# A change to a kernel

A Trainium2 kernel in raw Bass. Each change is traced through the code before it is run; then its result is given, and at the end why.

## The inputs

The reference program's inputs, by name, type and shape:

~~~text
x: float32 [32, 64, 256]
ctx_2048: float32 [32, 64, 256]
g_xattn: float32 [1]
g_ffn: float32 [1]
L0_ffn_router_weight: float32 [64, 256]
L0_ffn_gate_up_proj: float32 [64, 256, 256]
L0_ffn_down_proj: float32 [64, 256, 128]
~~~

## The kernel

This version passes the check below. Parts that the changes do not touch are left out, as marked.

~~~python
from contextlib import ExitStack
import concourse.bass as bass
from concourse import mybir
F32 = mybir.dt.float32
BF16 = mybir.dt.bfloat16
F32R = mybir.dt.float32r
I32 = mybir.dt.int32
U16 = mybir.dt.uint16
ALU = mybir.AluOpType
ACT = mybir.ActivationFunctionType
AX_X = mybir.AxisListType.X
P = 128
D = 256
B, S = 32, 64
TOK = B * S
N_HEAD = 8
HR = S // N_HEAD
TILES = TOK // P
# ... lines 19 to 22 left out
MT = D // P
SCALE = float(HR) ** -0.5
EPS = 1e-5
VC = HR + 1
VW = (HPT - 1) // 2 * 3 * VC + VC + 32
E = 64
I = 128
K8 = 8
CAP = TOK + P
MAIN = 320
ROWS_J = (P, P, MAIN - 2 * P)
NJ = len(ROWS_J)
DEST = D
ROW = DEST + E // 2
DUMMY = E * CAP
SLOTS = 8
WS = 4
# ... lines 40 to 51 stand in the diff
        self.b = b
    def tile(self, d):
        return self.b + d
    def slot(self, d):
        return (self.b + d) % PW
    def count(self, d, per_tile, extra):
        return (self.b + d) * per_tile + extra
    def slot_count(self, d, per_use, extra=0):
        return ((self.b + d) // PW + 1) * per_use + extra
    def row_slot(self, d):
        return (self.b + d) % XS
    def row_slot_count(self, d, per_use):
        return ((self.b + d) // XS + 1) * per_use
    def has(self, d):
        return 0 <= self.b + d < TILES
def need(eng, sem, value):
    if isinstance(value, int) and value <= 0:
        return
    eng.wait_ge(sem, value)
PARTS = 2
QK = PARTS * PARTS * HR
MAXR = 2 * QK
ROWS_K = MAXR + PARTS * GROUPS
def head(u, j):
    return 8 * (u // 4) + 4 * j + 2 * (u % 2) + u // 2 % 2
def group(u):
    return 4 * (u // 4) + 2 * (u % 2) + u // 2 % 2
AR = 6
def folds(t):
    return t % 3 == 2
def build(nc, x, keys, vals, g_attn, g_ffn, rwt, wexp, out, debug=None):
    with ExitStack() as ctx:
        def sb(name, shape, dt=F32):
            return ctx.enter_context(nc.sbuf_tensor(name, shape, dt))
        def sem(name):
# ... lines 87 to 93 stand in the diff
        QS = sb("QS", [P, PW, PARTS, D], F32R)
        KR = sb("KR", [P, PW, D])
        KS = sb("KS", [P, PW, PARTS, D], F32R)
        V = sb("V", [P, PW, MT, VW])
        PE_T = sb("PE_T", [P, EXP_RING, MT * D])
        MX = sb("MX", [P, 2, MT, GROUPS])
        MXR = sb("MXR", [P, 2, MT, ROWS_K], F32R)
        MXS = MXR[:, :, :, MAXR:].rearrange("p h r (a g) -> p h r a g", g=GROUPS)
        O2 = sb("O2", [P, 2 * D])
        RD = sb("RD", [P, MT * HPT])
        N = sb("N", [P, MT, HR, HPT])
        ST1 = sb("ST1", [P, PW, 6])
        MV1 = sb("MV1", [P, PW, 2])
        RS1 = sb("RS1", [P, PW, 2])
        ST2 = sb("ST2", [P, PW, 6])
        MV2 = sb("MV2", [P, PW, 2])
        RS2 = sb("RS2", [P, PW, 2])
        XN2 = sb("XN2", [P, XS, ROW])
        XT2 = sb("XT2", [P, PW, D])
        RW = sb("RW", [P, MT, E])
# ... lines 114 to 125 left out
        IDX = sb("IDX", [P, XS, K8], I32)
        TG = sb("TG", [P, 2])
        GIN = sb("GIN", [P, 2])
        IDENT = sb("IDENT", [P, P])
        UPPER = sb("UPPER", [P, P], BF16)
        ONES = sb("ONES", [P, P], BF16)
        ONESF = sb("ONESF", [E, P])
        NHALF = sb("NHALF", [P, 1])
        SELC = sb("SELC", [P, GROUPS])
        SILU0 = sb("SILU0", [P, 1])
        IOTI = sb("IOTI", [P, E], I32)
        BASE1 = sb("BASE1", [P, E])
        FILL = sb("FILL", [P, 2, ROW])
        ROWS8_I = sb("ROWS8_I", [P, TILES * K8], I32)
        ROWS8 = sb("ROWS8", [P, TILES * K8])
        BEFORE = sb("BEFORE", [P, TILES])
        PRM = sb("PRM", [P, TILES, E])
        GOES = sb("GOES", [P, TILES, E], U16)
# ... lines 144 to 150 stand in the diff
        EI_I = sb("EI_I", [E, 2], I32)
        EI = sb("EI", [E, 2])
        CNT = sb("CNT", [E, 8])
        CNI = sb("CNI", [E, 2], I32)
        NTB = sb("NTB", [E, 1], BF16)
        A1 = PE_T[0:E, 8, 0:NO]
        A2 = PE_T[0:E, 8, NO:2 * NO]
        RB = PE_T[0:E, 9, 0:NO]
        TB = PE_T[0:E, 10, 0:TAB_N]
        TABF = PE_T[0:1, 11, 0:TAB_N]
        TAB = PE_T[0:1, 10, 0:TAB_N].bitcast(I32)
        EXPS = PE_T.rearrange("p a b -> p (a b)")
        def exps(at, n, d):
            return EXPS[:, at:at + n * d].rearrange("p (n d) -> p n d", d=d)
        XET = exps(0, 2 * MT, MAIN).rearrange("p (b k) m -> p b k m", k=MT)
# ... lines 166 to 172 stand in the diff
        with ExitStack() as experts:
            XE = experts.enter_context(nc.sbuf_tensor("XE", [P, SLOTS, 2, ROW], F32))
            X3 = experts.enter_context(nc.sbuf_tensor("X3", [P, SLOTS // 2, ROW], F32))
            WP = experts.enter_context(nc.sbuf_tensor("WP", [P, WS, PARTS, WCOLS], F32R))
            XTP = experts.enter_context(nc.sbuf_tensor("XTP", [P, 2, PARTS, MT, 2 * MAIN], F32R))
            HP = experts.enter_context(nc.sbuf_tensor("HP", [P, 2, PARTS, MAIN], F32R))
            experts.enter_context(nc.sbuf_tensor("GAP", [P, P], F32))
            W = experts.enter_context(nc.sbuf_tensor("W", [P, SLOTS, WCOLS], F32))
        ACC = sb("ACC", [P, AR, K8, D])
        OT = sb("OT", [P, FS, D])
        FOLDS = [t for t in range(TILES) if folds(t)]
        DIAG = sb("DIAG", [P, len(FOLDS) * K8, P])
        def fold_ps(t):
            return SC[:, t // 3 % 2, 0, 0:D]
# ... lines 187 to 191 left out
        MISC_MAX4 = bass.AP(MISC_MAX.tensor, MISC_MAX.offset, [list(MISC_MAX.ap[0]), [0, GROUPS // 2], [1, D]])
# ... lines 193 to 200 left out
        XP = ST[:, 0:MT, :]
        GU = SC[:, :, :, 0:MAIN]
# ... lines 203 to 251 left out
        held = [sem(f"held_{n}") for n in ("sp", "dve", "pool", "act")]
# ... lines 253 to 256 left out
        indexed = sem("indexed")
        tab_pe = sem("tab_pe")
        tab_dve = sem("tab_dve")
        filled = sem("filled")
        w_in = [sem(f"w_in{n}") for n in range(SLOTS)]
        xe_in = [sem(f"xe_in{n}") for n in range(SLOTS)]
        x3_in = [sem(f"x3_in{n}") for n in range(SLOTS // 2)]
        xt_ps = sem("xt_ps")
        xt_high = sem("xt_high")
        xt_low = sem("xt_low")
        w_high = sem("w_high")
        w_low = sem("w_low")
        gu_ps = sem("gu_ps")
        silu_done = sem("silu_done")
        silu_table = sem("silu_table")
        h_done = sem("h_done")
        h_high = sem("h_high")
        h_low = sem("h_low")
# ... lines 275 to 281 stand in the diff
        o_xet = sem("o_xet")
        o_gu_ps = sem("o_gu_ps")
        o_silu = sem("o_silu")
        o_h = sem("o_h")
        o_y_ps = sem("o_y_ps")
        o_weighted = sem("o_weighted")
        o_added = sem("o_added")
        acc_in = [sem(f"acc_in{n}") for n in range(AR)]
        diag = sem("diag")
        folded = sem("folded")
        summed = sem("summed")
        added = sem("added")
        pair_out = [sem(f"pair_out{n}") for n in range(2)]
        fold_out = [sem(f"fold_out{n}") for n in range(2)]
        last_out = sem("last_out")
        SP_H, DVE_H, POOL_H, ACT_H = held
        def hold(eng, own, s, value):
            if isinstance(value, int):
                need(eng, s, value)
            else:
                eng.wait_ge(s, value)
                eng.sem_inc(own, 1)
        FILLS = E // 4 + 1
        TWO_FILLS = 5
        assert SLOTS % YS == 0 and SLOTS % 4 == 0
# ... lines 307 to 313 stand in the diff
            return slice(0, 2 * P + 2 * ROWS_J[2]) if n % 2 == 0 else slice(2 * P + 2 * ROWS_J[2], 2 * MAIN)
        def own(n):
            return slice(n % 2 * MAIN, (n % 2 + 1) * MAIN)
        def chunk(n, j):
            at = j * P if n % 2 == 0 else (j * P + ROWS_J[2]) % MAIN
            return slice(at, at + ROWS_J[j])
        def more(i, n):
            return not isinstance(i, int) or i * SLOTS + n < E
        UNITS = HPT // 2
        def strips(scr, s, j):
            return scr[s].rearrange("a c (p t m) -> (a c) p t m", p=2, t=2)[:, :, j, :]
        def q_strips(eng, s):
            for j in range(2):
                for c in range(2):
                    to = QK * j + QK // 2 * c
                    eng.dma_start(QC[to:to + QK // 2, s].bitcast(F32).rearrange("r (p g) d -> r p (g d)", p=2),
# ... lines 330 to 348 left out
        def _(sp):
# ... lines 350 to 355 left out
            sp.dma_start(GIN[:, 0:1], bass.AP(g_attn.tensor, 0, [[0, P], [1, 1]])).then_inc(gates_in, 16)
            sp.dma_start(GIN[:, 1:2], bass.AP(g_ffn.tensor, 0, [[0, P], [1, 1]])).then_inc(gates_in, 16)
# ... lines 358 to 371 left out
            def k_read(T, d):
# ... lines 373 to 375 left out
                for j in range(2):
                    for at, of, n in ((0, 0, 2 * HR), (2 * HR, HR, HR), (3 * HR, 0, HR)):
                        to = QK * j + at
                        sp.dma_start(KP[to:to + n, s].bitcast(F32)
# ... lines 380 to 391 left out
            def load_weights(i, n):
                e = i * SLOTS + n
                sp.dma_start(W[:, n, :], wexp[bass.ds(e, 1)].rearrange("a p c -> (a p) c")).then_inc(w_in[n], 16)
# ... lines 395 to 410 left out
                    k_write(T, 2)
                    q_write(T, 2)
            turns(turn)
            for n in range(SLOTS):
                load_weights(0, n)
            for n in range(PW):
                uses = 16 * len(range(n, TILES, PW))
                sp.wait_ge(kr_in[n], uses)
                sp.wait_ge(k_in[n], 6 * uses)
                sp.wait_ge(q_in[n], 4 * uses)
                sp.wait_ge(v_in[n], uses)
                sp.wait_ge(k_out[n], uses)
                sp.wait_ge(q_out[n], uses)
            sp.wait_ge(st_done, HPT * TILES)
# ... lines 425 to 439 stand in the diff
                load_others(n, at)
            sp.wait_ge(tab_dve, TAB_OPS)
            at0, at1 = places(0, 0), places(0, 1)
            for n in range(XS):
                sp.wait_ge(dispatched[n], 16 * K8 * len(range(n, TILES, XS)))
            sp.wait_ge(filled, 16 * FILLS)
            load_others(0, at0)
            load_others(1, at1)
            load_first(0, at0)
            load_first(1, at1)
            for n in range(2, SLOTS):
                load_rows(0, n)
            over = sp.value_load(TAB[0:1, TAB_N - 1:TAB_N], min_val=0, max_val=NO)
            with sp.Fori(1, E // SLOTS) as i:
                for n in range(SLOTS):
                    hold(sp, SP_H, y_weighted, (i * SLOTS + n - SLOTS) * NJ + NJ)
                    hold(sp, SP_H, indexed, (i * SLOTS + n - SLOTS) * 2 + 2)
                    load_weights(i, n)
# ... lines 458 to 465 stand in the diff
                    e = sp.value_load(TAB[0:1, bass.ds(i + NO, 1)], min_val=0, max_val=E - 1)
                    hold(sp, SP_H, o_free, i + 1)
                    sp.dma_start(XE[:, 0, 0, :], x_rows[bass.ds(r, P), :]).then_inc(o_loaded, 16)
                    sp.dma_start(W[:, 0, :], wexp[bass.ds(e, 1)].rearrange("a p c -> (a p) c")
                                 ).then_inc(o_loaded, 16)
                sp.wait_ge(o_added, 16 * NO)
            for t in range(TILES):
                of = t - AR
                if of >= 0 and folds(of):
                    sp.wait_ge(folded, of // 3 + 1)
                elif of >= 0:
                    sp.wait_ge(summed, 2 * K8 * (of // 3 + 1))
                sp.dma_start(ACC[:, t % AR].rearrange("p k d -> p (k d)"),
                             y_rows[t * P * K8:(t + 1) * P * K8, :].rearrange("(p k) d -> p (k d)", k=K8)
# ... lines 480 to 486 left out
        def _(pool):
# ... lines 488 to 492 left out
            nc.gpsimd.iota(IOTI[:, :], pattern=[[CAP, E]], base=1 + P, channel_multiplier=0).then_inc(pool_const, 1)
            nc.gpsimd.memset(FILL[:, :, :], 0.0).then_inc(pool_const, 1)
            nc.gpsimd.iota(ROWS8_I[:, :].rearrange("p (t k) -> p t k", k=K8), pattern=[[P * K8, TILES], [1, K8]], base=0,
                           channel_multiplier=K8).then_inc(pool_const, 1)
            nc.gpsimd.iota(NI_I[:, :], pattern=[[1, NO]], base=0, channel_multiplier=0).then_inc(pool_const, 1)
            nc.gpsimd.iota(EI_I[:, 0:1], pattern=[[1, 1]], base=0, channel_multiplier=1).then_inc(pool_const, 1)
            nc.gpsimd.iota(EI_I[:, 1:2], pattern=[[1, 1]], base=0, channel_multiplier=CAP).then_inc(pool_const, 1)
            pool.wait_ge(pool_const, 10)
            for n in range(2):
                nc.gpsimd.iota(FILL[:, n, DEST:ROW].bitcast(U16), pattern=[[0, E]], base=TOK * K8,
                               channel_multiplier=1).then_inc(pool_const, 1)
            nc.gpsimd.affine_select(out=IDENT[:, :], in_=IDENT[:, :], compare_op=ALU.not_equal, fill=1.0, base=0,
                                    pattern=[[-1, P]], channel_multiplier=1).then_inc(pool_const, 1)
            nc.gpsimd.affine_select(out=UPPER[:, :], in_=UPPER[:, :], compare_op=ALU.is_gt, fill=0.0, base=0,
                                    pattern=[[1, P]], channel_multiplier=-1).then_inc(pool_const, 1)
            nc.gpsimd.affine_select(out=SELC[:, :], in_=SELC[:, :], compare_op=ALU.not_equal, fill=1.0, base=-MAXR,
                                    pattern=[[-1, GROUPS]], channel_multiplier=1).then_inc(pool_const, 1)
            pool.wait_ge(pool_const, 16)
            nc.gpsimd.affine_select(out=SELC[:, :], in_=SELC[:, :], compare_op=ALU.not_equal, fill=1.0,
                                    base=-MAXR - GROUPS, pattern=[[-1, GROUPS]], channel_multiplier=1
                                    ).then_inc(pool_const, 1)
            pool.wait_ge(pool_const, 17)
            def fill(n):
                if n < E // 4:
# ... lines 517 to 523 stand in the diff
                nc.gpsimd.tensor_tensor(rs[:, s, 0:1], mv[:, s, 1:2], NHALF[:, :], ALU.pow).then_inc(done, 1)
                need(pool, done, T.count(d, 2, 1))
                nc.gpsimd.tensor_scalar(rs[:, s, 1:2], mv[:, s, 0:1], rs[:, s, 0:1], -1.0, ALU.mult, ALU.mult).then_inc(done, 1)
            def key_low(T, d):
                s = T.slot(d)
                if T.has(d - PW):
                    need(pool, k_out[s], T.slot_count(d - PW, 16))
                need(pool, k_high, T.count(d, 1, 1))
                nc.gpsimd.tensor_tensor(KS[:, s, 1], KR[:, s], KS[:, s, 0].bitcast(F32), ALU.subtract
                                        ).then_inc(k_low, 1)
            def fills(T, k):
                n = 2 * T.b + k if T.b < TWO_FILLS else T.b + TWO_FILLS
                if n < FILLS and (k == 0 or T.b < TWO_FILLS):
                    pool.wait_ge(scored, UNITS * T.b + 4 * k + 1)
                    fill(n)
            def keep(T):
                if T.has(-4):
                    need(pool, ranked, T.count(-4, 1, 1))
                    nc.gpsimd.tensor_copy(GOES[:, T.b - 4], XN2[:, T.row_slot(-4), DEST:ROW].bitcast(U16)).then_inc(kept, 1)
                    nc.gpsimd.tensor_tensor(PRM[:, T.b - 4], PR[:, T.slot(-4)], MASK[:, T.slot(-4)], ALU.mult).then_inc(kept, 1)
            def dispatch(T, a, b):
                if T.has(-4):
# ... lines 546 to 549 left out
                    for k in range(a, b):
                        if k in (2, 4, 6) and T.has(-1) and T.b < TILES - 1:
                            need(pool, st_done, T.count(-1, HPT, 4 + 2 * k))
                        pool.indirect_dma_start(x_rows, bass.IndirectOffsetOnAxis(ap=IDX[:, rows, k:k + 1], axis=0),
# ... lines 554 to 587 left out
            end(TILES - 1)
            pool.wait_ge(tab_dve, TAB_OPS)
            over = pool.value_load(TAB[0:1, TAB_N - 1:TAB_N], min_val=0, max_val=NO)
            def send(i, n):
                e = i * SLOTS + n
                hold(pool, POOL_H, indexed, e * 2 + 2)
                for j in range(2):
                    hold(pool, POOL_H, y_weighted, e * NJ + (j + 1))
                    if j and more(i, n + 4):
                        hold(pool, POOL_H, xt_high, e + 5)
                    pool.indirect_dma_start(
                        y_rows, bass.IndirectOffsetOnAxis(ap=IDXE[:, n % YS, j:j + 1], axis=0),
                        Y[:, n % YS, j, :], None, bounds_check=TOK * K8 - 1, oob_is_err=False).then_inc(sent[n % YS], 16)
                if n % 2:
                    hold(pool, POOL_H, y_weighted, e * NJ + NJ)
# ... lines 603 to 610 stand in the diff
                for n in range(SLOTS):
                    send(i, n)
            for n in range(SLOTS):
                send(E // SLOTS - 1, n)
            with pool.If(over > 0):
                pool.sem_inc(o_free, 1)
                with pool.Fori(0, NO) as i:
                    hold(pool, POOL_H, o_weighted, i * 2 + 2)
                    pool.indirect_dma_start(
                        y_rows, bass.IndirectOffsetOnAxis(ap=IDXO[:, :], axis=0),
                        Y[:, 0, 0, :], None, bounds_check=TOK * K8 - 1, oob_is_err=False).then_inc(o_added, 16)
                    hold(pool, POOL_H, o_added, i * 16 + 16)
                    pool.sem_inc(o_free, 1)
        @block.vector
        def _(dve):
# ... lines 626 to 628 left out
            def ln1_stats(T, d):
# ... lines 630 to 638 left out
                nc.vector.tensor_scalar(MV1[:, s, 1:2], MV1[:, s, 1:2], EPS, None, ALU.add).then_inc(ln1, 1)
# ... lines 640 to 646 left out
            def take_max(T, u):
                need(dve, scored, T.count(0, UNITS, u + 1))
                nc.vector.tensor_reduce(MX[:, u // 4].rearrange("p r (j g) -> p j r g", j=2)[:, :, :, group(u) % 4],
                                        SC[:, u % 2, :, :].rearrange("p j (r n) -> p j r n", r=MT),
                                        axis=AX_X, op=ALU.max, negate=True).then_inc(max_done, 1)
# ... lines 652 to 658 left out
            def residual(T):
                s = T.slot(-3)
                need(dve, *o_ready(T.b - 3))
                nc.vector.scalar_tensor_tensor(out=x_at(T, -3), in0=MISC_O if T.b - 3 < O_T else END_O, scalar=TG[:, 0:1], in1=x_at(T, -3),
                                               op0=ALU.mult, op1=ALU.add).then_inc(att, 1)
                need(dve, att, T.count(-3, 4, 1))
                nc.vector.bn_stats(ST2[:, s], x_at(T, -3)).then_inc(att, 1)
            def ln2(T):
# ... lines 667 to 670 left out
                nc.vector.tensor_scalar(MV2[:, s, 1:2], MV2[:, s, 1:2], EPS, None, ALU.add).then_inc(att, 1)
            def weigh(T):
# ... lines 673 to 676 left out
                for r in range(MT):
                    inv = RD[:, r * HPT:(r + 1) * HPT]
                    nc.vector.tensor_tensor(N[:, r].rearrange("p c (g b) -> p g b c", b=2), heads[:, r * GROUPS:(r + 1) * GROUPS, :, 0:HR],
                                            bass.AP(inv.tensor, inv.offset, [list(inv.ap[0]), [2, GROUPS], [1, 2], [0, HR]]),
                                            ALU.mult).then_inc(weighed, 1)
            def positions(T):
                s = T.slot(-4)
                need(dve, *pos_ready(T.b - 4))
                nc.vector.tensor_tensor(SL[:, s], pos_ps(T.b - 4), BASE1[:, :], ALU.add).then_inc(place, 1)
            def largest(T):
                s = T.slot(-3)
                need(dve, *logits_ready(T.b - 3))
                nc.vector.tensor_reduce(NM[:, s], e_ps(T.b - 3), axis=AX_X, op=ALU.max, negate=True).then_inc(route, 1)
            def indices_of(T):
                s = T.slot(-4)
                need(dve, place, T.count(-4, 4, 1))
                nc.vector.tensor_tensor(SLM[:, s], SL[:, s], MASK[:, s], ALU.mult).then_inc(place, 1)
# ... lines 694 to 696 left out
                nc.vector.tensor_scalar(IDX[:, T.row_slot(-4)], S8[:, s], -1.0, None, ALU.add).then_inc(place, 1)
            def route_rest(T):
# ... lines 699 to 704 left out
                nc.vector.tensor_scalar(PR[:, s], EX[:, s], RSE[:, s], None, ALU.mult).then_inc(route, 1)
# ... lines 706 to 709 left out
            def route_end(T):
                s = T.slot(-3)
                need(dve, route, T.count(-3, 7, 5))
                nc.vector.tensor_scalar(MASK[:, s], REST[:, s], 0.0, None, ALU.is_lt).then_inc(route, 1)
                need(dve, route, T.count(-3, 7, 6))
                nc.vector.tensor_tensor(SEEN[:, T.slot(-2)], SEEN[:, s], MASK[:, s], ALU.add).then_inc(route, 1)
                if T.has(-3 - XS):
                    need(dve, kept, T.count(-3 - XS, 2, 1))
                nc.vector.tensor_tensor_scan(XN2[:, T.row_slot(-3), DEST:ROW].bitcast(U16), ONES[:, 0:E], MASK[:, s],
                                             BEFORE[:, T.b - 3:T.b - 2], ALU.mult, ALU.add).then_inc(ranked, 1)
            FIRST_PICKS = 2 * (TILES * K8 // 2 - (E - 2 * SLOTS))
            def order_weight(t, at):
                if not (isinstance(at, int) and at == 0):
                    need(dve, picked, at)
                nc.vector.scalar_tensor_tensor(
                    out=PICK[:, :], in0=GOES[:, bass.ds(t, 1), :].rearrange("p a e -> p (a e)"),
                    scalar=ROWS8[:, bass.ds(at, 1)], in1=PRM[:, bass.ds(t, 1), :].rearrange("p a e -> p (a e)"),
                    op0=ALU.is_equal, op1=ALU.mult, accum_out=W8[:, bass.ds(at, 1)]).then_inc(picked, 1)
# ... lines 728 to 736 left out
            def constants():
# ... lines 738 to 740 left out
                nc.vector.tensor_copy(EI[:, :], EI_I[:, :]).then_inc(dve_const, 1)
                nc.vector.tensor_copy(ROWS8[:, :], ROWS8_I[:, :]).then_inc(dve_const, 1)
                dve.wait_ge(dve_const, 7)
                nc.vector.tensor_scalar(BEFORE[:, :], ROWS8[:, :].rearrange("p (t k) -> p t k", k=K8)[:, :, 0], -1.0, None, ALU.add
# ... lines 745 to 805 left out
            weigh(Turn(t + 3 + 2))
            placed(t + 2)
            attended(t + 3)
            chosen(t + 3)
            placed(t + 3)
            n_tab = [0]
            def tab(ins, last=False):
                n_tab[0] += 1
                ins.then_inc(tab_dve, 1)
                if not last:
                    dve.wait_ge(tab_dve, n_tab[0])
            dve.wait_ge(tab_pe, 1)
            tab(nc.vector.tensor_copy(CNT[:, 0:1], SC[0:E, 0, 0, 0:1]))
            tab(nc.vector.tensor_scalar(CNT[:, 7:8], CNT[:, 0:1], float(MAIN), None, ALU.max))
# ... lines 820 to 833 stand in the diff
            tab(nc.vector.tensor_scalar(TB[:, NO:2 * NO], A1[:, :], EI[:, 0:1], None, ALU.mult))
            tab(nc.vector.tensor_scalar(TB[:, 2 * NO:2 * NO + E], IDENT[0:E, 0:E], CNT[:, 0:1], None, ALU.mult))
            tab(nc.vector.tensor_copy(TB[:, 2 * NO + E:TAB_N], CNT[:, 1:2]))
            dve.wait_ge(tab_pe, 3)
            tab(nc.vector.tensor_copy(TABF[:, :], SC[0:1, 1, 0, 0:TAB_N]))
            tab(nc.vector.tensor_scalar(TABF[:, 0:NO], TABF[:, 0:NO], float(DUMMY), None, ALU.add))
            tab(nc.vector.tensor_copy(TAB[:, :], TABF[:, :]))
            assert n_tab[0] == TAB_OPS
            over = dve.value_load(TAB[0:1, TAB_N - 1:TAB_N], min_val=0, max_val=NO)
            def low_rows(i, n):
                e = i * SLOTS + n
                need(dve, xt_high, e + 1)
                at, q = turned(n), n // 2 % 2
                nc.vector.tensor_tensor(XTP[:, q, 1, :, at], XP[:, :, 0:at.stop - at.start], XTP[:, q, 0, :, at].bitcast(F32),
# ... lines 848 to 855 left out
            for at in range(FIRST_PICKS):
                if at % K8 == 0:
                    dve.wait_ge(kept, 2 * (at // K8) + 2)
                order_weight(at // K8, at)
            def hidden(i, n):
                e, b = i * SLOTS + n, n % 2
                need(dve, silu_done, e + 1)
                if not (isinstance(i, int) and e < 2):
                    need(dve, h_high, e - 1)
                nc.vector.tensor_tensor(HT[:, b, :], GU[:, b, 1, :], SG[:, b, :], ALU.mult).then_inc(h_done, 1)
            def low_hidden(i, n):
                e, b = i * SLOTS + n, n % 2
                need(dve, h_high, e + 1)
                nc.vector.tensor_tensor(HP[:, b, 1], HT[:, b, :], HP[:, b, 0].bitcast(F32), ALU.subtract
# ... lines 870 to 886 stand in the diff
            def expert_step(i, n):
                hidden(i, n)
                pick(i, n, 0)
                if more(i, n + 2):
                    low_rows(i, n + 2)
                low_hidden(i, n)
                pick(i, n, 1)
                if more(i, n + 2):
                    low_weights(i, n + 2)
                indices(i, n)
            for n in range(2):
                low_rows(0, n)
            for n in range(SLOTS):
                expert_step(0, n)
# ... lines 901 to 906 left out
            with dve.If(over > 0):
                with dve.Fori(0, NO) as i:
                    need(dve, o_silu, i + 1)
                    nc.vector.tensor_tensor(HT[:, 0, 0:P], GU[:, 0, 1, 0:P], SG[:, 0, 0:P], ALU.mult).then_inc(o_h, 1)
                    need(dve, o_y_ps, i + 1)
                    e = dve.value_load(TAB[0:1, bass.ds(i + NO, 1)], min_val=0, max_val=E - 1)
                    dest = XE[:, 0, 0, DEST:ROW].bitcast(U16)
                    nc.vector.tensor_copy(IDXO[:, :], dest[:, bass.ds(e, 1)]).then_inc(o_weighted, 1)
                    nc.vector.tensor_copy(Y[:, 0, 0, :], YP[0]).then_inc(o_weighted, 1)
            dve.wait_ge(picked, TILES * K8)
            nc.vector.tensor_scalar(W8[:, :], W8[:, :], TG[:, 1:2], None, ALU.mult).then_inc(gated, 1)
            dve.wait_ge(gated, 1)
            def weigh_row(a, k, to, before):
# ... lines 920 to 923 left out
                nc.vector.scalar_tensor_tensor(out=OT[:, to, :], in0=ACC[:, a % AR, k, :], scalar=W8[:, a * K8 + k:a * K8 + k + 1],
                                               in1=OT[:, to, :] if k else X[:, a, :], op0=ALU.mult, op1=ALU.add
# ... lines 926 to 931 left out
            def add_fold(m):
                need(dve, fold_out[m % 2], m // 2 * 16)
                need(dve, folded, m + 1)
                nc.vector.tensor_tensor(OT[:, 4 + m % 2, :], fold_ps(3 * m + 2), X[:, 3 * m + 2, :], ALU.add).then_inc(added, 1)
# ... lines 936 to 945 left out
        def _(act):
# ... lines 947 to 994 left out
            def exps(T, u):
                for j in range(2):
                    n = 2 * u + j
                    h = HPT * (T.b - 1) + n
                    if n % 4 == 0:
                        need(act, pv_done, T.count(-1, J, n // 4 - EXP_RING // 4 + 1))
                    need(act, st_done, T.count(-1, HPT, n + 1))
                    nc.scalar.activation(PE_T[:, h % EXP_RING, :], ST[:, j, :], ACT.Exp, scale=SCALE).then_inc(exp_done, 1)
# ... lines 1003 to 1011 left out
            def select(s):
                of = SELC[MAXR:P, :]
                return (KP[MAXR:P, s].rearrange("r (p g) d -> r p g d", p=2),
                        bass.AP(of.tensor, of.offset, [list(of.ap[0]), [0, 2], [1, GROUPS], [0, D]]))
# ... lines 1016 to 1020 left out
            def turn(T):
                for u in range(UNITS):
                    if T.has(-1):
                        exps(T, u)
# ... lines 1025 to 1048 left out
            exps(T, 0)
            turned_sums(Turn(t + 2 + 2))
            normalise2(Turn(t + 1 + 3))
            exps(T, 1)
            put_max(T, -1, 1)
            copy_xt(Turn(t + 1 + 3))
            exps(T, 2)
            exps(T, 3)
            shares(Turn(t + 1 + 3))
            exps(T, 4)
            exps(T, 5)
            normalise2(Turn(t + 2 + 3))
            exps(T, 6)
            copy_xt(Turn(t + 2 + 3))
            exps(T, 7)
# ... lines 1064 to 1068 left out
            def high_rows(i, n):
                e, b = i * SLOTS + n, n % 2
                if not (isinstance(i, int) and e < 4):
# ... lines 1072 to 1075 left out
            def high_weights(i, n):
                e, w = i * SLOTS + n, n % WS
                if not (isinstance(i, int) and e < WS):
                    need(act, y_ps, e - WS + 1)
                need(act, w_in[n % SLOTS], (i + n // SLOTS) * 16 + 16)
                nc.scalar.copy(WP[:, w, 0], W[:, n % SLOTS, :]).then_inc(w_high, 1)
            def gate(i, n):
                e, b = i * SLOTS + n, n % 2
                if not (isinstance(i, int) and e < 2):
                    need(act, h_done, e - 1)
                need(act, gu_ps, e + 1)
                nc.scalar.activation(SG[:, b, :], GU[:, b, 0, :], ACT.Silu).then_inc(silu_done, 1)
            def high_hidden(i, n):
                e, b = i * SLOTS + n, n % 2
                if not (isinstance(i, int) and e < 2):
                    need(act, y_ps, e - 1)
                need(act, h_done, e + 1)
                nc.scalar.copy(HP[:, b, 0], HT[:, b, :]).then_inc(h_high, 1)
            def weighted(i, n):
# ... lines 1095 to 1104 stand in the diff
                if more(i, n + 2):
                    high_rows(i, n + 2)
                high_hidden(i, n)
                if more(i, n + 2):
                    high_weights(i, n + 2)
                if not (isinstance(i, int) and i == 0 and n == 0):
                    weighted(i, n - 1)
            nc.scalar.activation(SILU0[:, :], NHALF[:, :], ACT.Silu).then_inc(silu_table, 1)
            act.wait_ge(st_done, HPT * TILES)
            for n in range(2):
                high_weights(0, n)
            act.wait_ge(tab_dve, TAB_OPS)
            over = act.value_load(TAB[0:1, TAB_N - 1:TAB_N], min_val=0, max_val=NO)
            for n in range(2):
                high_rows(0, n)
# ... lines 1120 to 1127 left out
            with act.If(over > 0):
                with act.Fori(0, NO) as i:
# ... lines 1130 to 1133 left out
                act.wait_ge(o_added, 16 * NO)
# ... lines 1135 to 1139 left out
            def store(at, n, to, done):
                act.dma_start(out[at * P:(at + n) * P, :].rearrange("(a p) d -> p a d", p=P), OT[:, to:to + n, :]).then_inc(done, 16)
# ... lines 1142 to 1153 left out
        def _(pe):
            pe.wait_ge(pool_const, 17)
            def first_scores(T, u):
                s0 = T.slot(0)
                if T.has(0):
# ... lines 1159 to 1162 left out
                    for r in range(MT):
# ... lines 1164 to 1169 left out
            def second_scores(T, u):
                s1 = T.slot(-1)
                if T.has(-1):
# ... lines 1173 to 1181 left out
                    for j in range(2):
                        need(pe, exp_done, T.count(-1, HPT, 2 * u + j - 1))
                        for r in range(MT):
# ... lines 1185 to 1187 left out
            def sums(T, d, k):
# ... lines 1189 to 1194 left out
                for r in range(MT):
                    for u in (2 * k, 2 * k + 1):
                        for j in range(2):
                            n, g, h = head(u, j), 2 * j + u % 2, HPT * (T.b + d) + 2 * u + j
                            at = n // 2 * 3 * VC + b * VC
                            mm = nc.tensor.matmul(OX[32 * g:32 * g + 32, p * D:(p + 1) * D], V[:, s, r, at:at + 32],
                                                  PE_T[:, h % EXP_RING, r * D:(r + 1) * D],
                                                  start=(r == 0 and b == 0), stop=(r == 1 and b == 1))
                mm.then_inc(pv_done, 1)
            def turn_sums(T):
                need(pe, o_copied, T.count(-2, 1, 1))
                for r in range(MT):
# ... lines 1207 to 1210 left out
            def max_rows(T, h):
                for r in range(MT):
                    mm = nc.tensor.transpose(MISC[0:ROWS_K, r * P:(r + 1) * P], MXR[:, h, r].bitcast(F32), IDENT[:, :])
                return mm
            def logits(T):
                s, to = T.slot(-3), e_ps(T.b - 3)
                for k in range(MT):
                    mm = nc.tensor.matmul(to, XT2[:, s, k * P:(k + 1) * P], RW[:, k, :], start=(k == 0), stop=(k == MT - 1))
                return mm
            def before_it(T):
                s, to = T.slot(-3), pos_ps(T.b - 3)
                need(pe, route, T.count(-3, 7, 7))
                nc.tensor.matmul(to, UPPER[:, :], MASK[:, s], start=True, stop=False)
                return nc.tensor.matmul(to, ONES[:, :], SEEN[:, s], start=False, stop=True)
            def turned_rows(T, to):
                need(pe, norm2, T.count(-3, 1, 1))
                for k in range(MT):
                    mm = nc.tensor.transpose(to[:, k * P:(k + 1) * P], XN2[:, T.row_slot(-3), k * P:(k + 1) * P], IDENT[:, :])
                return mm
            def outputs(T, to):
                need(pe, weighed, T.count(-2, 2, 2))
                for r in range(MT):
                    mm = nc.tensor.transpose(to[:, r * P:(r + 1) * P], N[:, r].rearrange("p c n -> p (c n)"), IDENT[:, :])
# ... lines 1234 to 1321 left out
            sums(T, -1, 1)
            second_scores(T, 7)
            end_logits_of(t + 2)
            sums(T, -1, 2)
            sums(Turn(t + 3 + 2), -2, 3)
            turn_sums(Turn(t + 3 + 2))
            end_before(t + 2)
            end_outputs(t + 3)
            end_rows(t + 3)
            end_logits_of(t + 3)
            end_before(t + 3)
            last = TILES % PW
            pe.wait_ge(dve_const, 8)
            pe.wait_ge(route, 7 * TILES)
# ... lines 1336 to 1342 stand in the diff
            nc.tensor.matmul(SC[0:1, 1, 0, 0:TAB_N], ONESF[:, 0:1], TB[:, :], start=True, stop=True
                             ).then_inc(tab_pe, 1)
            pe.wait_ge(tab_dve, TAB_OPS)
# ... lines 1346 to 1352 stand in the diff
                    need(pe, xt_low, e)
                for k in range(MT):
                    for j in range(2):
                        mm = nc.tensor.transpose(XP[:, k, j * P:(j + 1) * P], XE[:, s, j, k * P:(k + 1) * P], IDENT[:, :])
                    if n % 2 == 0:
                        mm = nc.tensor.transpose(XP[:, k, 2 * P:3 * P], X3[:, s // 2, k * P:(k + 1) * P], IDENT[:, :])
                mm.then_inc(xt_ps, 1)
            def gate_up(i, n):
                e, b = i * SLOTS + n, n % 2
                need(pe, xt_low, e + 1)
                need(pe, w_low, e + 1)
                if not (isinstance(i, int) and e < 2):
                    need(pe, h_done, e - 1)
                for c in range(2):
                    steps = [(k, a) for k in range(MT) for a in PRODUCTS]
# ... lines 1368 to 1372 left out
            def down(i, n):
                e, b = i * SLOTS + n, n % 2
                need(pe, h_low, e + 1)
                if not (isinstance(i, int) and e < 1):
                    need(pe, y_weighted, e * NJ)
                for j in range(NJ):
                    for at, (ha, wa) in enumerate(PRODUCTS):
                        mm = nc.tensor.matmul(YP[j][0:ROWS_J[j]], HP[:, b, ha, chunk(n, j)], WP[:, n % WS, wa, 4 * I:],
                                              start=(at == 0), stop=(at == len(PRODUCTS) - 1))
                mm.then_inc(y_ps, 1)
            def expert_step(i, n):
# ... lines 1384 to 1386 left out
                if not (isinstance(i, int) and i == 0 and n == 0):
# ... lines 1388 to 1398 left out
            with pe.If(over > 0):
                with pe.Fori(0, NO) as i:
                    need(pe, o_loaded, i * 32 + 32)
                    for k in range(MT):
                        mm = nc.tensor.transpose(XP[:, k, 0:P], XE[:, 0, 0, k * P:(k + 1) * P], IDENT[:, :])
                    mm.then_inc(o_xt_ps, 1)
                    need(pe, o_xet, i + 1)
                    for c in range(2):
                        for k in range(MT):
                            mm = nc.tensor.matmul(GU[:, 0, c, 0:P], W[:, 0, k * 2 * I + c * I:k * 2 * I + (c + 1) * I],
                                                  XET[:, 0, k, 0:P], start=(k == 0), stop=(k == MT - 1))
# ... lines 1410 to 1423 left out
def kernel(x, ctx_2048, g_xattn, g_ffn, L0_ffn_router_weight, L0_ffn_gate_up_proj, L0_ffn_down_proj):
# ... lines 1425 to 1430 left out
    rows = tiles(x).reshape(TOK, D)
    keys = tiles(ctx_2048)
    vals = np.zeros((TILES, P, MT, VW), f)
    ctx_t = np.ascontiguousarray(ctx_2048).reshape(TILES, HPT, HR, MT, P).transpose(0, 4, 3, 1, 2)
    heads = np.ones((TILES, P, MT, HPT, VC), f)
    heads[..., :HR] = ctx_t
    pairs = vals[..., :HPT // 2 * 3 * VC].reshape(TILES, P, MT, HPT // 2, 3, VC)
    pairs[..., 0::2, :] = heads.reshape(TILES, P, MT, HPT // 2, 2, VC)
    vals[..., :HPT // 2 * 3 * VC] = pairs.reshape(TILES, P, MT, HPT // 2 * 3 * VC)
    gu = np.ascontiguousarray(L0_ffn_gate_up_proj).reshape(E, 2 * I, MT, P).transpose(0, 3, 2, 1).reshape(E, P, 4 * I)
    dn = np.ascontiguousarray(L0_ffn_down_proj).transpose(0, 2, 1)
    arrays = {
# ... lines 1443 to 1448 left out
        "experts_dram": np.ascontiguousarray(np.concatenate([gu, dn], axis=2)),
    }
    nc = bacc.Bacc("TRN2", target_bir_lowering=False, num_devices=1)
    aps = [nc.dram_tensor(n, a.shape, F32, kind="ExternalInput").ap() for n, a in arrays.items()]
    out = nc.dram_tensor("out_dram", (TOK, D), F32, kind="ExternalOutput").ap()
# ... lines 1454 to 1457 left out
~~~

## The check

Each version is built for the chip and then run in the instruction-level simulator with its race detector on. The run must end, and the outputs must be finite and agree with the reference within bounds. A version can fail by a data race, a semaphore race, a deadlock, NaN or inf, wrong values, a read of memory that it has not written, or a refusal by the build. The simulator fills memory that was never written with NaN and refuses most reads of bytes that still belong to an earlier tile.

## Change 1, to the kernel above

~~~diff
--- before.py
+++ after.py
@@ -40,12 +40,12 @@
 PRODUCTS = ((0, 0), (0, 1), (1, 0))
 FS = 7
 YS = 4
-NO = max(k * (min(TOK, TOK * K8 // k) - MAIN + P - 1) // P for k in range(1, E + 1) if TOK * K8 // k > MAIN)
+NO = max(k * (min(TOK, TOK * K8 // k) - MAIN + P - 1) // P + E - k for k in range(1, E + 1) if TOK * K8 // k > MAIN)
 WCOLS = 2 * 2 * I + D
 EXP_RING = 12
 PW = 3
 XS = 4
-TAB_OPS = 21
+TAB_OPS = 25
 TAB_N = 2 * NO + E + 1
 class Turn:
     def __init__(self, b):
@@ -87,7 +87,7 @@
             return ctx.enter_context(nc.semaphore(name))
         q_scr = nc.dram_tensor("q_scr", [PW, PARTS, HR, HPT * D], F32, kind="Internal").ap()
         k_scr = nc.dram_tensor("k_scr", [PW, PARTS, HR, HPT * D], F32, kind="Internal").ap()
-        x_rows = nc.dram_tensor("x_rows", [DUMMY + P, ROW], F32, kind="Internal").ap()
+        x_rows = nc.dram_tensor("x_rows", [DUMMY + 2 * P, ROW], F32, kind="Internal").ap()
         y_rows = nc.dram_tensor("y_rows", [TOK * K8 + P, D], F32, kind="Internal").ap()
         X = sb("X", [P, TILES, D])
         XN = sb("XN", [P, PW, D])
@@ -144,7 +144,7 @@
         W8 = sb("W8", [P, TILES * K8])
         PICK = sb("PICK", [P, E])
         IDXE = sb("IDXE", [P, YS, 2], I32)
-        IDX3 = sb("IDX3", [P, 2, 1], I32)
+        IDX3 = sb("IDX3", [P, SLOTS // 2, 1], I32)
         IDXO = sb("IDXO", [P, 1], I32)
         NI_I = sb("NI_I", [E, NO], I32)
         NI = sb("NI", [E, NO])
@@ -166,7 +166,7 @@
         SG = exps(2 * MT * MAIN, 2, MAIN)
         HT = exps(2 * MT * MAIN + 2 * MAIN, 2, MAIN)
         Y = exps(2 * MT * MAIN + 4 * MAIN, 2 * YS, D).rearrange("p (b j) d -> p b j d", j=2)
-        Y3 = exps(2 * MT * MAIN + 4 * MAIN + 2 * YS * D, 2, D)
+        Y3 = exps(2 * MT * MAIN + 4 * MAIN + 2 * YS * D, SLOTS // 2, D)
         with ExitStack() as attention:
             QC = attention.enter_context(nc.sbuf_tensor("QC", [P, PW, GROUPS, D], F32R))
             KP = attention.enter_context(nc.sbuf_tensor("KP", [P, PW, HPT, D], F32R))
@@ -275,7 +275,7 @@
         y_ps = sem("y_ps")
         y_weighted = sem("y_weighted")
         sent = [sem(f"sent{n}") for n in range(YS)]
-        sent3 = [sem(f"sent3{n}") for n in range(2)]
+        sent3 = [sem(f"sent3{n}") for n in range(SLOTS // 2)]
         o_free = sem("o_free")
         o_loaded = sem("o_loaded")
         o_xt_ps = sem("o_xt_ps")
@@ -307,7 +307,7 @@
         def sent_up_to(i, n):
             return sent[n % YS], (i * (SLOTS // YS) + (n // YS + 1)) * 32
         def sent3_up_to(i, n):
-            return sent3[n // 2 % 2], (i * (SLOTS // 4) + (n // 4 + 1)) * 16
+            return sent3[n // 2 % (SLOTS // 2)], (i + n // SLOTS + 1) * 16
         def half(n):
             return slice(n % 2 * ROWS_J[2], (n % 2 + 1) * ROWS_J[2])
         def turned(n):
@@ -425,15 +425,15 @@
             def places(i, n):
                 e = i * SLOTS + n
                 count = sp.value_load(TAB[0:1, bass.ds(e + 2 * NO, 1)], min_val=0, max_val=TOK)
-                def row(behind):
-                    at = e * CAP + (count - behind) * (count > behind) if behind else e * CAP + count
-                    return sp.snap(at).with_bounds(min_val=0, max_val=DUMMY - P)
-                return [row(behind) for behind in (0, P, P + ROWS_J[2])]
+                last = DUMMY + (count + (e * CAP - P - DUMMY)) * (count > P - 1)
+                others = e * CAP + (count - P - ROWS_J[2]) * (count > P + ROWS_J[2])
+                return (sp.snap(last).with_bounds(min_val=0, max_val=DUMMY),
+                        sp.snap(others).with_bounds(min_val=0, max_val=DUMMY - P))
             def load_first(n, at):
-                for j in range(2):
-                    sp.dma_start(XE[:, n, j, :], x_rows[bass.ds(at[j], P), :]).then_inc(xe_in[n], 16)
+                sp.dma_start(XE[:, n].rearrange("p j d -> p (j d)"),
+                             x_rows[bass.ds(at[0], 2 * P), :].rearrange("(p j) d -> p (j d)", j=2)).then_inc(xe_in[n], 16)
             def load_others(n, at):
-                sp.dma_start(X3[half(n), n // 2, :], x_rows[bass.ds(at[2], ROWS_J[2]), :]).then_inc(x3_in[n // 2], 16)
+                sp.dma_start(X3[half(n), n // 2, :], x_rows[bass.ds(at[1], ROWS_J[2]), :]).then_inc(x3_in[n // 2], 16)
             def load_rows(i, n):
                 at = places(i, n)
                 load_first(n, at)
@@ -458,8 +458,8 @@
                     load_rows(i, n)
             for n in range(YS):
                 sp.wait_ge(sent[n], 32 * E // YS)
-            for n in range(2):
-                sp.wait_ge(sent3[n], 16 * E // 4)
+            for n in range(SLOTS // 2):
+                sp.wait_ge(sent3[n], 16 * E // SLOTS)
             with sp.If(over > 0):
                 with sp.Fori(0, NO) as i:
                     r = sp.value_load(TAB[0:1, bass.ds(i, 1)], min_val=0, max_val=DUMMY)
@@ -517,7 +517,8 @@
                     to = bass.AP(x_rows.tensor, 4 * n * CAP * ROW, [[2 * ROW, P // 2], [CAP * ROW, 4], [1, 2 * ROW]])
                     of = bass.AP(FILL[:, :, :].tensor, 0, [[2 * ROW, P // 2], [0, 4], [1, 2 * ROW]])
                     return pool.dma_start(to, of).then_inc(filled, 16)
-                return pool.dma_start(x_rows[DUMMY:DUMMY + P, :], FILL[:, 0, :]).then_inc(filled, 16)
+                return pool.dma_start(x_rows[DUMMY:DUMMY + 2 * P, :].rearrange("(p j) d -> p (j d)", j=2),
+                                      FILL[:, :, :].rearrange("p j d -> p (j d)")).then_inc(filled, 16)
             def deviation(T, d, mv, rs, ready, per_tile, done):
                 s = T.slot(d)
                 need(pool, ready, T.count(d, per_tile, per_tile))
@@ -603,8 +604,8 @@
                     if more(i, n + 4):
                         hold(pool, POOL_H, w_high, e + 5)
                     pool.indirect_dma_start(
-                        y_rows, bass.IndirectOffsetOnAxis(ap=IDX3[:, n // 2 % 2, :], axis=0),
-                        Y3[:, n // 2 % 2, :], None, bounds_check=TOK * K8 - 1, oob_is_err=False).then_inc(sent3[n // 2 % 2], 16)
+                        y_rows, bass.IndirectOffsetOnAxis(ap=IDX3[:, n // 2, :], axis=0),
+                        Y3[:, n // 2, :], None, bounds_check=TOK * K8 - 1, oob_is_err=False).then_inc(sent3[n // 2], 16)
             for n in range(SLOTS):
                 send(0, n)
             with pool.Fori(1, E // SLOTS - 1) as i:
@@ -820,14 +821,18 @@
             tab(nc.vector.tensor_scalar(CNI[:, 0:1], CNT[:, 7:8], float(P - 1 - MAIN), None, ALU.add))
             tab(nc.vector.tensor_scalar(CNI[:, 1:2], CNI[:, 0:1], 7, None, ALU.arith_shift_right))
             tab(nc.vector.tensor_copy(CNT[:, 1:2], CNI[:, 1:2]))
-            tab(nc.vector.tensor_copy(NTB[:, :], CNI[:, 1:2]))
+            tab(nc.vector.tensor_scalar(CNT[:, 5:6], CNT[:, 0:1], float(P), None, ALU.is_lt))
+            tab(nc.vector.tensor_scalar(CNT[:, 6:7], CNT[:, 0:1], 0.0, CNT[:, 5:6], ALU.is_gt, ALU.mult))
+            tab(nc.vector.tensor_tensor(CNT[:, 1:2], CNT[:, 1:2], CNT[:, 6:7], ALU.add))
+            tab(nc.vector.tensor_copy(NTB[:, :], CNT[:, 1:2]))
+            tab(nc.vector.tensor_scalar(CNT[:, 5:6], CNT[:, 5:6], float(MAIN), None, ALU.mult))
+            tab(nc.vector.tensor_scalar(CNT[:, 4:5], CNT[:, 0:1], EI[:, 1:2], CNT[:, 5:6], ALU.add, ALU.add))
             dve.wait_ge(tab_pe, 2)
             tab(nc.vector.tensor_copy(CNT[:, 2:3], SC[0:E, 0, 1, 0:1]))
             tab(nc.vector.tensor_tensor(CNT[:, 3:4], CNT[:, 2:3], CNT[:, 1:2], ALU.add))
             tab(nc.vector.tensor_scalar(A1[:, :], NI[:, :], CNT[:, 2:3], None, ALU.is_ge))
             tab(nc.vector.tensor_scalar(A2[:, :], NI[:, :], CNT[:, 3:4], None, ALU.is_lt))
             tab(nc.vector.tensor_tensor(A1[:, :], A1[:, :], A2[:, :], ALU.mult))
-            tab(nc.vector.tensor_tensor(CNT[:, 4:5], CNT[:, 0:1], EI[:, 1:2], ALU.add))
             tab(nc.vector.tensor_scalar(RB[:, :], NI[:, :], CNT[:, 2:3], float(-P), ALU.subtract, ALU.mult))
             tab(nc.vector.tensor_scalar(RB[:, :], RB[:, :], CNT[:, 4:5], float(-MAIN - DUMMY), ALU.add, ALU.add))
             tab(nc.vector.tensor_tensor(TB[:, 0:NO], RB[:, :], A1[:, :], ALU.mult))
@@ -870,17 +875,17 @@
                                         ).then_inc(h_low, 1)
             def indices(i, n):
                 e, s = i * SLOTS + n, n % SLOTS
-                need(dve, xe_in[s], i * 32 + 32)
+                need(dve, xe_in[s], i * 16 + 16)
                 need(dve, x3_in[s // 2], i * 32 + 32)
                 if not (isinstance(i, int) and e < YS):
                     need(dve, *sent_up_to(i, n - YS))
                 dest = XE[:, s, :, DEST:ROW].bitcast(U16)
                 nc.vector.tensor_copy(IDXE[:, n % YS, :], dest[:, 0:2, bass.ds(e, 1)]
                                       .rearrange("p j a -> p (j a)")).then_inc(indexed, 1)
-                if not (isinstance(i, int) and e < 4):
-                    need(dve, *sent3_up_to(i, n - 4))
+                if not (isinstance(i, int) and e < SLOTS):
+                    need(dve, *sent3_up_to(i, n - SLOTS))
                 dest = X3[half(n), s // 2, DEST:ROW].bitcast(U16)
-                nc.vector.tensor_copy(IDX3[half(n), n // 2 % 2, :], dest[:, bass.ds(e, 1)]).then_inc(indexed, 1)
+                nc.vector.tensor_copy(IDX3[half(n), n // 2, :], dest[:, bass.ds(e, 1)]).then_inc(indexed, 1)
             def pick(i, n, a):
                 if not isinstance(i, int):
                     order_weight(i * 2 + (FIRST_PICKS - 2 * SLOTS) // K8 + n // 4, i * (2 * SLOTS) + FIRST_PICKS - 2 * SLOTS + n * 2 + a)
@@ -1095,10 +1100,12 @@
                 e, b = i * SLOTS + n, n % 2
                 need(act, y_ps, e + 1)
                 for j in range(NJ):
-                    if not (isinstance(i, int) and e < 4):
-                        need(act, *(sent_up_to(i, n - YS) if j < 2 else sent3_up_to(i, n - 4)))
+                    if j < 2 and not (isinstance(i, int) and e < YS):
+                        need(act, *sent_up_to(i, n - YS))
+                    if j == 2 and not (isinstance(i, int) and e < SLOTS):
+                        need(act, *sent3_up_to(i, n - SLOTS))
                     r = slice(0, P) if j < 2 else half(n)
-                    to = Y[:, n % YS, j, :] if j < 2 else Y3[r, n // 2 % 2, :]
+                    to = Y[:, n % YS, j, :] if j < 2 else Y3[r, n % SLOTS // 2, :]
                     nc.scalar.copy(to, YP[j][0:ROWS_J[j]]).then_inc(y_weighted, 1)
             def expert_step(i, n):
                 gate(i, n)
@@ -1336,7 +1343,7 @@
             pe.wait_ge(place, 4 * TILES)
             nc.tensor.matmul(SC[0:E, 0, 0, 0:1], SEEN[:, last], ONES[:, 0:1], start=True, stop=True
                              ).then_inc(tab_pe, 1)
-            pe.wait_ge(tab_dve, 6)
+            pe.wait_ge(tab_dve, 9)
             nc.tensor.matmul(SC[0:E, 0, 1, 0:1], UPPER[0:E, 0:E], NTB[:, :], start=True, stop=True
                              ).then_inc(tab_pe, 1)
             pe.wait_ge(tab_dve, TAB_OPS - 3)
@@ -1346,7 +1353,7 @@
             over = pe.value_load(TAB[0:1, TAB_N - 1:TAB_N], min_val=0, max_val=NO)
             def rows_t(i, n):
                 e, s = i * SLOTS + n, n % SLOTS
-                need(pe, xe_in[s], (i + n // SLOTS) * 32 + 32)
+                need(pe, xe_in[s], (i + n // SLOTS) * 16 + 16)
                 if n % 2 == 0:
                     need(pe, x3_in[s // 2], (i + n // SLOTS) * 32 + 32)
                 if not (isinstance(i, int) and e < 1):
~~~

### Trace

1. Hunks in order.
 - Constants: `NO` gains `+ E - k`, `TAB_OPS` goes from 21 to 25, and `TAB_N` follows `NO`.
 - `x_rows` gains P rows.
 - `IDX3` and `Y3` go from 2 slots to `SLOTS // 2` = 4, and `sent3` to 4 semaphores with a new `sent3_up_to`.
 - `places` returns two starts, and `load_first` is one DMA of 2P rows, so `xe_in` counts 16 per use.
 - SP's tail waits on four `sent3`.
 - The last `fill` writes 2P dummy rows.
 - Pool's third send uses slot `n // 2`.
 - The table arithmetic on `CNT`, `NTB` gains operations.
 - `indices` and `weighted` use the new slots and waits.
 - PE waits `tab_dve` 9 and `xe_in` 16.

2. `NO`. The maximum is at k = 8: 8*(2048-320+127)//128 = 115, plus 56, giving 171. `TAB_N` = 342 + 65 = 407. `A2` ends at 342 and `TB` at 407, inside a `PE_T` slot of `MT * D` = 512 floats. The matmul into `SC[0:1, 1, 0, 0:TAB_N]` writes 407 fp32, under the 512 of one bank as the Trainium skill's PSUM page gives it; the declaration of `SC` is left out. `NI` and `NI_I` grow 224 bytes each; the SBUF total cannot be formed here.

3. `TAB_OPS`. In order: two copies/max, `CNI` twice, `CNT1`, `CNT5`, `CNT6`, `CNT1`, `NTB` make 9, matching `pe.wait_ge(tab_dve, 9)`. `CNT5` and `CNT4` make 11; `CNT2`, `CNT3`, `A1`, `A2`, `A1`, `RB`, `RB`, `TB` make 19; three more `TB` writes make 22 = `TAB_OPS - 3`; three `TABF`/`TAB` writes make 25. The count agrees. The pointer scalars `EI[:, 1:2]` and `CNT[:, 5:6]` are both fp32, so they have the same dtype, as the skill's VectorE page requires of a pair. Each operation waits on the one before through `tab`.

4. `places`. With count >= 128, `last` = e*CAP + count - 128, and 256 rows reach e*CAP + count + 127, the last token's row since tokens start at e*CAP + P. With count = 128 it starts at e*CAP, in the filled rows. With count < 128 it is `DUMMY`, and rows `DUMMY..DUMMY+255` are written by the wider fill. Are the small experts' tokens lost? `CNT6` adds one overflow tile, and `CNT4` gains MAIN, so the overflow row is e*CAP + count, whose 128 rows hold every token. `others` is unchanged. The pairing of row 2p+j with partition p, half j is the same in `XE[:, s, j, ...]` for data and destination, so scattering follows it.

5. `xe_in`: one DMA adds 16 per use; DVE waits `i * 16 + 16` and PE `(i + n // SLOTS) * 16 + 16`. These agree.

6. `sent3`. Slot n//2 is sent once per trip, at odd n. `sent3_up_to(1, -8)` gives slot -4 % 4 = 0 and (1 - 1 + 1)*16 = 16; `sent3_up_to(1, -7)` gives the same pair. On the last trip, i = 7, it is 112, and the tail waits 16*64//8 = 128. The ring is sound in its counts.

7. `Y3`'s bytes. `EXPS` is `PE_T` flattened to 12*512 = 6144 floats. `XET` is 0..1280, `SG` 1280..1920, `HT` 1920..2560, `Y` 2560..4608. `Y3` starts at 4608; it formerly ended at 5120 and now ends at 4608 + 4*256 = 5632. It stays inside 6144, but what else lives at 5120..5632? That is slot 10, and the unchanged line says `TAB = PE_T[0:1, 10, 0:TAB_N].bitcast(I32)`. So `Y3[:, 2]` lies over `TAB` entries 0..255 and `Y3[:, 3]` over 256..406, on partition 0.

8. Is `TAB` dead by then? No. `places(i, n)` does `sp.value_load(TAB[0:1, bass.ds(e + 2 * NO, 1)])` for every trip, at entries 342..405, all inside `Y3[:, 3]`. The overflow loops read `TAB[0:1, bass.ds(i, 1)]` and `i + NO` later still.

9. The writer. ACT's `weighted(0, 6)` at j = 2 takes `r = half(6)` = partitions 0:64 and `to = Y3[r, 3, :]`, so partition 0 of `Y3[:, 3]` is overwritten by expert outputs. `weighted(0, 4)` does the same to entries 0..255.

10. Is the write ordered against SP's reads? SP in trip i = 1 reads the count for e = 8+n after `y_weighted` reaches n*3 + 3. For e = 12 that is 15, for e = 13 it is 18, both met before expert 6's copies. ACT runs `weighted(6)` in step 7, after `high_rows(9)`. That stretch needs `xt_ps` for expert 9, so the reads for e = 8 and 9 do precede it. For e = 10, 11, 12 and 13 no such chain exists: `high_rows(10)` comes after `weighted(6)` on ACT. The other waits of `weighted(0, 6)` are `y_ps` 7 and, for j < 2, the `sent` count of e = 2; at j = 2 the new condition `e < SLOTS` skips `sent3`. None of these stands behind SP's read for e = 13. So an SP read and an ACT write share bytes with nothing ordering them. Some hold lines of SP's loop are left out, but they can only delay SP; they put no wait on ACT.

11. What follows in the same trip. For e = 14, SP holds for `y_weighted` 21, which includes expert 6's third copy, so it then loads entry 356 as the bits of a float. A nonzero float's bits exceed TOK or are negative, so the count breaks its bounds and the row start is nonsense. That is a certain later corruption, even where the earlier reads win.

12. Remaining places. Reads of `over` at entry 406 come before the expert work on each engine, and the `TB`/`RB` uses end at `TAB_OPS`. Pool's `IDX3` slots and DVE's `indexed` holds match.

13. Weighing. Arithmetic, counts and ring waits close. The enlarged `Y3` covers the live count table. The unordered pair of step 10 (SP reading `TAB` for e = 10..13 against ACT writing `Y3[0:64, 3]` for expert 6) is met before the garbage count of step 11, on every schedule. A race detector can be expected to report it first; an out-of-bounds row from the garbage count would be the second candidate.

Verdict before the run: it fails with a data race (chance of passing: 3 in 100).

### Result

The version failed with a data race.

~~~text
RaceCondition: Single-core race (core 0)
WRITE(PE_T) without proper synchronization with prior op READ(PE_T) which is SP_sequencer instruction #375, but this WRITE is only synchronized with SP_sequencer instructions through #367.
Prior Instruction I-875 :  SP TensorLoad out=[R[SP_tmp_load_PE_T_868]] in=[dt.int32@PE_T_set:R[SP_tmp_873][[6144, 1], [1, 1]], dt.int32@PE_T_set:R[SP_tpb_base_hi][[6144, 1], [1, 1]]] 
Current Instruction I-5879 : ACT TensorCopy out=[dt.float32@PE_T_set+5376:[[6144, 64], [1, 256]]] in=[dt.float32@OX_set:[[512, 64], [1, 256]]]  update:S[y_weighted]++1
~~~

## Why change 1 failed

Another version passed the same check. Against the failing version:

~~~diff
--- before.py
+++ after.py
@@ -157,8 +157,8 @@
         A2 = PE_T[0:E, 8, NO:2 * NO]
         RB = PE_T[0:E, 9, 0:NO]
         TB = PE_T[0:E, 10, 0:TAB_N]
-        TABF = PE_T[0:1, 11, 0:TAB_N]
-        TAB = PE_T[0:1, 10, 0:TAB_N].bitcast(I32)
+        TABF = PE_T[0:1, 10, 0:TAB_N]
+        TAB = PE_T[0:1, 11, 0:TAB_N].bitcast(I32)
         EXPS = PE_T.rearrange("p a b -> p (a b)")
         def exps(at, n, d):
             return EXPS[:, at:at + n * d].rearrange("p (n d) -> p n d", d=d)
~~~

`Y3` grew to `SLOTS // 2` slots, so it covers `EXPS` 4608..5631. `TAB = PE_T[0:1, 10, 0:TAB_N]` starts at 10 * 512 = 5120, so `Y3[:, 2]` lies over entries 0..255 and `Y3[:, 3]` over 256..406. The per-expert counts, entries 342..405, fall in `Y3[:, 3]`.

The message shows this overlap: the ACT write is at `PE_T_set+5376` = 4608 + 3 * 256, on 64 partitions, `weighted` for an even expert with n = 6. I-875 is an SP load of `PE_T` at a register address, likely `value_load` in `places(i, n)`; the expert is not named. ACT was ordered only through SP's #367, the read is #375, and no printed wait of `weighted` covers that read. The rule, two unordered accesses to the same bytes, one of them a write, comes from the message.

In the kernel before the change `Y3` ended at 5120, where `TAB` begins.

The repair swaps `TABF` and `TAB`: `TAB` moves to slot 11, 5632 onward, just past `Y3`. `TABF`, now under `Y3`, is last read in the table arithmetic. This cures the fault.

A chip would be harmed: SP reads entry 356 for expert 14 after `y_weighted` 21, hence after expert 6's copy overwrote it (not run).

The trace in hindsight. The forecast was right. Steps 7 to 10 decided it.

Step 10, "Some hold lines of SP's loop are left out": false; both holds, `load_weights` and `load_rows` are all printed.

Step 11, "so the count breaks its bounds": false for typical experts. Partition 0 of the third tile is a token row only from count 320; below that it is a filled row, so the output is zero and the count is read as zero, within bounds but wrong.

Step 12, "come before the expert work on each engine": false for SP, which reads `over` after the row loads of the first eight experts (`load_others` and `load_first` for 0 and 1, `load_rows(0, n)` for 2 to 7); `w_in` 32, needed before `weighted(6)`, orders it.

Step 10's xt_ps wait in `high_rows` rests on left-out lines. The result confirms the race; the expert read stays open. The passing version lacks step 11's corruption.

To carry over. When a view carved out of a shared buffer gains slots, recompute its end offset and compare it with every other view of that buffer still read later, here the count table that SP reads inside its expert loop.
